# A change to a kernel

A Trainium2 kernel in raw Bass. Each change is traced through the code before it is run; then its result is given, and at the end why.

## The inputs

The reference program's inputs, by name, type and shape:

~~~text
x: float32 [4, 512, 512]
ctx_1024: float32 [4, 512, 256]
L0_xattn_in_proj_w: float32 [512, 256]
L0_xattn_conv_w: float32 [512, 1, 4]
L0_xattn_conv_b: float32 [512]
L0_xattn_x_proj_w: float32 [48, 512]
L0_xattn_dt_proj_w: float32 [512, 16]
L0_xattn_dt_proj_b: float32 [512]
L0_xattn_A_log: float32 [512, 16]
L0_xattn_D: float32 [512]
L0_ffn_gate_w: float32 [16, 512]
L0_ffn_sgate_w: float32 [1, 512]
L0_ffn_w13: float32 [16, 704, 512]
L0_ffn_w2: float32 [16, 512, 352]
L0_ffn_shared_gate_up_w: float32 [2816, 512]
L0_ffn_shared_down_w: float32 [512, 1408]
L1_xattn_in_proj_w: float32 [512, 256]
L1_xattn_conv_w: float32 [512, 4]
L1_xattn_conv_b: float32 [512]
L1_xattn_x_proj_w: float32 [48, 512]
L1_xattn_dt_proj_w: float32 [512, 16]
L1_xattn_dt_proj_b: float32 [512]
L1_xattn_A_log: float32 [512, 16]
L1_xattn_D: float32 [512]
L1_ffn_w_gate: float32 [2048, 512]
L1_ffn_w_up: float32 [2048, 512]
L1_ffn_w_down: float32 [512, 2048]
~~~

## The kernel

This version passes the check below. Parts that the changes do not touch are left out, as marked.

~~~python
import concourse.bass as bass
from concourse import mybir
from contextlib import ExitStack
F32 = mybir.dt.float32
F16 = mybir.dt.float16
BF16 = mybir.dt.bfloat16
I32 = mybir.dt.int32
U32 = mybir.dt.uint32
ALU = mybir.AluOpType
ACT = mybir.ActivationFunctionType
AX = mybir.AxisListType
ds = bass.ds
P = 128
B, L, H = 4, 512, 512
T = B * L
TT = T // P
DM = 256
DI, NS, DC, DR = 512, 16, 4, 16
KC = DI // P
HC = KC // 2
HK = H // P
E, TOPK, IE = 16, 4, 352
ISH = 1408
NSH = ISH // IE
NSTEP = T * TOPK // P + E
# ... lines 26 to 28 left out
WS = 256.0
# ... lines 30 to 33 left out
R = 4
# ... lines 35 to 38 left out
STEPS = 2 * NS
# ... lines 40 to 45 left out
    def sb(self, name, shape, dt=F32):
        return self.ctx.enter_context(self.nc.sbuf_tensor(f"{self.tag}_{name}", shape, dt))
    def ps(self, name, shape, dt=F32):
        return self.ctx.enter_context(self.nc.psum_tensor(f"{self.tag}_{name}", shape, dt))
    def sem(self, name):
        self.sems.append(self.ctx.enter_context(self.nc.semaphore(f"{self.tag}_{name}")))
        return self.sems[-1]
    def clear(self):
        with self.nc.Block() as block:
            @block.sync
            def _(sp):
                for s in self.sems:
                    sp.sem_clear(s)
# ... lines 59 to 67 stand in the diff
        self.cw = m.sb("cw", [P, KC, DC])
        self.cb = m.sb("cb", [P, KC])
        self.db = m.sb("db", [P, KC])
        self.alog = m.sb("alog", [P, KC, NS])
        self.A = m.sb("A", [P, KC, NS])
        self.Dv = m.sb("Dv", [P, KC])
        self.ident = m.sb("ident", [P, P])
        self.U = m.sb("U", [P, dbl, KC, L])
        self.dlt = m.sb("dlt", [P, dbl, KC, L])
        self.du = m.sb("du", [P, dbl, KC, L])
        self.bc3 = m.sb("bc3", [96, dbl, L], BF16)
        self.low = m.sb("low", [P, L])
        self.Cs = m.sb("Cs", [P, R, L])
        self.dA = m.sb("dA", [P, ring, HC, L])
# ... lines 82 to 87 stand in the diff
        else:
            self.acc = m.sb("acc", [P, KC, L])[:]
            self.tmp = m.sb("tmp", [P, KC, L])[:]
        self.bu = m.ps("bu", [P, HC, L])
        self.pB = m.ps("pB", [P, L])
        self.pC = m.ps("pC", [P, L]) if alone else self.pB
        self.pY = [m.ps(f"pY{k}", [P, L]) for k in range(HC)] if alone else None
        self.pw = [m.ps(f"pw{i}", [P, L]) for i in range(2)] if alone else [self.bu[:, k, :] for k in range(2)]
        self.loaded = m.sem("loaded")
        self.cx_in = m.sem("cx_in")
# ... lines 98 to 103 stand in the diff
        self.u_rdy = m.sem("u_rdy")
        self.xp_rdy = m.sem("xp_rdy")
        self.dts_rdy = m.sem("dts_rdy")
        self.bc_split = m.sem("bc_split")
        self.dtz_rdy = m.sem("dtz_rdy")
        self.ar_rdy = m.sem("ar_rdy")
# ... lines 110 to 113 left out
        self.d_step = m.sem("d_step")
# ... lines 115 to 125 left out
        self.y_dram = m.sem("y_dram")
    def load(self, sp):
        d, l = self.d, self.l
        for dst, src in [(self.ident[:], d["ident"]), (self.sel[:], d["sel"]),
                         (self.w_in[:], d[f"w_in{l}"].rearrange("(k p) n -> p k n", p=P)),
                         (self.w_x[:], d[f"w_x{l}"].rearrange("(k p) n -> p k n", p=P)),
                         (self.w_up[96:96 + DR, :], d[f"w_up{l}"]),
                         (self.cw[:], d[f"cw{l}"].rearrange("(k p) n -> p k n", p=P)),
# ... lines 134 to 143 stand in the diff
            sp.wait_ge(self.y_out, 2 * b + 2)
        else:
            sp.wait_ge(self.acc_done, (b + 1) * STEPS + R)
        sp.dma_start(y_ssm[b * L:(b + 1) * L, :].rearrange("(k p) n -> p k n", p=P),
                     self.U[:, b % self.dbl, :, :]).then_inc(self.y_dram, 16)
# ... lines 149 to 170 stand in the diff
        mm.then_inc(self.xp_rdy, 1)
    def pe_dt(self, pe, b, c):
        pe.wait_ge(self.dts_rdy, b + 1)
        if c == 1:
            pe.wait_ge(self.bc_split, 5 * (b + 1))
        if c >= 2:
            pe.wait_ge(self.ar_rdy, b * KC + c - 1)
        self.nc.tensor.matmul(self.pw[(c + 1) % 2][:], self.w_up[96:96 + DR, c * P:(c + 1) * P],
                              self.low[96:96 + DR, :], start=True, stop=True).then_inc(self.dtz_rdy, 1)
    def pe_spread_b(self, pe, b, s, n):
        pe.wait_ge(self.bu_done, s + 1)
        if not self.alone:
            pe.wait_ge(self.c_evac, s + 1)
        self.nc.tensor.matmul(self.pB[:], self.sel[:, ds(n, 1), :], self.bc3[:, b % self.dbl, :],
                              start=True, stop=True).then_inc(self.b_rdy, 1)
    def pe_spread_c(self, pe, b, s, n):
        if self.alone:
# ... lines 188 to 190 left out
        self.nc.tensor.matmul(self.pC[:], self.sel[:, ds(n + NS, 1), :], self.bc3[:, b % self.dbl, :],
                              start=True, stop=True).then_inc(self.c_rdy, 1)
    def pe_y_init(self, pe, b, half):
        if 2 * b + half > 0:
            pe.wait_ge(self.y_out, 2 * b + half)
        for k in range(HC):
            mm = self.nc.tensor.matmul(self.pY[k][:], self.diagD[:, half * HC + k, :],
                                       self.U[:, b % self.dbl, half * HC + k, :],
                                       start=True, stop=False, skip_group_check=True)
        mm.then_inc(self.y_init, 1)
    def pe_sum(self, pe, s, j, last=False):
        pe.wait_ge(self.prod_done, s + 1 + R)
        for k in range(HC):
            mm = self.nc.tensor.matmul(self.pY[k][:], self.ident[:], self.hs[:, j, k, :],
                                       start=False, stop=last, skip_group_check=True)
# ... lines 206 to 212 stand in the diff
        act.sem_inc(self.c_evac, 1)
        act.wait_ge(self.a_neg, 1)
        act.wait_ge(self.diag_rdy, KC + 1 if self.alone else 1)
    def act_conv(self, act, b, c):
        act.wait_ge(self.in_rdy, b * KC + c + 1)
        if b:
            act.wait_ge(self.d_step, 3 * b)
            if not self.alone:
# ... lines 221 to 226 stand in the diff
            act.wait_ge(self.y_dram, 16 * (b - self.dbl + 1))
        self.nc.scalar.activation(self.U[:, b % self.dbl, :, :], self.acc, ACT.Silu).then_inc(self.u_rdy, 1)
    def act_dt(self, act, b):
        act.wait_ge(self.xp_rdy, b + 1)
# ... lines 231 to 238 stand in the diff
    def act_e(self, act, b):
        act.wait_ge(self.ar_rdy, (b + 1) * KC)
        self.nc.scalar.activation(self.acc, self.acc, ACT.Exp, scale=-1.0).then_inc(self.e_rdy, 1)
    def act_ln(self, act, b):
        act.wait_ge(self.q_rdy, b + 1)
        self.nc.scalar.activation(self.tmp, self.tmp, ACT.Ln, bias=1.0).then_inc(self.ln_rdy, 1)
# ... lines 245 to 248 left out
    def act_exp(self, act, b, half, s, n, j):
        nc, q = self.nc, j % self.ring
        act.wait_ge(self.scan_done, s + 1)
        for k in range(HC):
            c = half * HC + k
            ex = nc.scalar.activation(self.dA[:, q, k, 1:L], self.dlt[:, b % self.dbl, c, 1:L], ACT.Exp,
                                      scale=self.A[:, c, ds(n, 1)])
        ex.then_inc(self.exp_rdy, 1)
    def act_y(self, act, b, half):
        act.wait_ge(self.sum_done, (2 * b + half + 1) * NS + R)
        for k in range(HC):
            cp = self.nc.scalar.copy(self.U[:, b % self.dbl, half * HC + k, :], self.pY[k][:])
# ... lines 261 to 267 stand in the diff
        nc.vector.memset(self.dA[:, :, :, 0:1], 0.0).then_inc(self.diag_rdy, 1)
        dve.sem_inc(self.bu_done, 1)
        dve.sem_inc(self.scan_done, self.ring)
    def dve_conv(self, dve, b, c):
        g, acc, cw = b * KC + c, self.acc, self.cw
        dve.wait_ge(self.conv_a, g + 1)
        for t in range(1, DC):
            if t > 1:
                dve.wait_ge(self.conv_v, 3 * g + t - 1)
            self.nc.vector.scalar_tensor_tensor(
                out=acc[:, c, t:L], in0=self.pw[c % 2][:, 0:L - t], scalar=cw[:, c, DC - 1 - t:DC - t],
                in1=acc[:, c, t:L], op0=ALU.mult, op1=ALU.add).then_inc(self.conv_v, 1)
    def dve_split(self, dve, b):
        V, q, part, rest, ps = self.nc.vector, 5 * b, self.bc3[:, b % self.dbl, :], self.low[64:96, :], self.pw[0]
# ... lines 282 to 284 left out
        V.tensor_tensor(rest, ps[64:96, :], part[64:96, :], ALU.subtract).then_inc(self.bc_split, 1)
        V.tensor_tensor(part[32:64, :], ps[32:64, :], part[32:64, :], ALU.subtract).then_inc(self.bc_split, 1)
# ... lines 287 to 289 left out
        V.tensor_tensor(part[64:96, :], rest, part[64:96, :], ALU.subtract).then_inc(self.bc_split, 1)
    def dve_t(self, dve, b):
# ... lines 292 to 295 left out
        V.tensor_tensor(self.acc, self.acc, self.tmp, ALU.subtract).then_inc(self.q_rdy, 1)
    def dve_delta(self, dve, b):
        V, D_ = self.nc.vector, self.dlt[:, b % self.dbl, :, :]
        dve.wait_ge(self.q_rdy, b + 1)
        V.tensor_tensor(D_, D_, self.acc, ALU.add).then_inc(self.d_step, 1)
        dve.wait_ge(self.d_step, 3 * b + 1)
        dve.wait_ge(self.ln_rdy, b + 1)
        V.tensor_tensor(D_, D_, self.tmp, ALU.add).then_inc(self.d_step, 1)
        dve.wait_ge(self.d_step, 3 * b + 2)
        V.tensor_tensor(self.du[:, b % self.dbl, :, :], D_, self.U[:, b % self.dbl, :, :], ALU.mult)\
         .then_inc(self.d_step, 1)
    def dve_step(self, dve, b, half, s, j):
# ... lines 308 to 310 left out
        nc.vector.tensor_tensor(self.bu[:], self.du[:, b % self.dbl, half * HC:(half + 1) * HC, :],
                                self.pB[:].unsqueeze(1).to_broadcast([P, HC, L]), ALU.mult).then_inc(self.bu_done, 1)
        if self.alone:
            dve.wait_ge(self.sum_done, s + 1)
        else:
            dve.wait_ge(self.acc_done, s + 1)
        dve.wait_ge(self.exp_rdy, s + 1)
        dve.wait_ge(self.bu_done, s + 2)
        nc.vector.tensor_tensor_scan(self.hs[:, j, :, :].rearrange("p k t -> p (k t)"),
                                     self.dA[:, q, :, :].rearrange("p k t -> p (k t)"),
                                     self.bu[:].rearrange("p k t -> p (k t)"),
# ... lines 322 to 327 stand in the diff
        U = self.U[:, b % self.dbl, :, :]
        pool.wait_ge(self.d_step, 3 * (b + 1))
        self.nc.gpsimd.tensor_tensor(U, U, self.Dv[:].unsqueeze(2).to_broadcast([P, KC, L]), ALU.mult)\
            .then_inc(self.y_init, 1)
        pool.wait_ge(self.y_init, b + 1)
    def pool_add(self, pool, b, half, s, j):
        Y = self.U[:, b % self.dbl, half * HC:(half + 1) * HC, :]
        pool.wait_ge(self.prod_done, s + 1 + R)
        pool.wait_ge(self.acc_done, s + R)
        self.nc.gpsimd.tensor_tensor(Y, Y, self.hs[:, j, :, :], ALU.add).then_inc(self.acc_done, 1)
    def pool_step(self, pool, s, j):
        pool.wait_ge(self.scan_done, s + 1 + self.ring)
        pool.wait_ge(self.c_evac, s + 2)
        self.nc.gpsimd.tensor_tensor(self.hs[:, j, :, :], self.hs[:, j, :, :],
                                     self.Cs[:, j:j + 1, :].to_broadcast([P, HC, L]), ALU.mult)\
            .then_inc(self.prod_done, 1)
def ssm_first(nc, d, X, y_ssm):
    with ExitStack() as ctx:
        m = Mem(nc, ctx, "ssm0")
        S = Ssm(nc, m, 0, d, dbl=2, ring=R, alone=True)
        NCH = 2 * B * STEPS // R
        CW = NEX * WE // NCH
        wst = m.sb("wst", [P, 2, CW])
        whi = m.sb("whi", [P, 2, CW], F16)
        wlo = m.sb("wlo", [P, 2, CW], F16)
# ... lines 353 to 358 stand in the diff
        LAG = R - 1
        with nc.Block() as block:
            @block.sync
            def _(sp):
                S.load(sp)
                S.load_ctx(sp, 0)
                def w_load(k, i):
                    sp.dma_start(wst[:, k, :], d["w_all"][:, ds(i * (2 * CW) + k * CW, CW)]).then_inc(w_in[k], 16)
                def w_store(k, i, n):
                    sp.wait_ge(lo_rdy, n)
                    sp.dma_start(d["w_hi"][:, ds(i * (2 * CW) + k * CW, CW)], whi[:, k, :]).then_inc(w_out[k], 16)
                    sp.dma_start(d["w_lo"][:, ds(i * (2 * CW) + k * CW, CW)], wlo[:, k, :]).then_inc(w_out[k], 16)
# ... lines 371 to 378 left out
                    w_store(k, NCH // 2 - 1, NCH - 1 + k)
                sp.wait_ge(x_in, 16)
                for k in range(2):
                    sp.wait_ge(w_out[k], 16 * NCH)
                sp.wait_ge(S.y_dram, 16 * B)
            @block.tensor
            def _(pe):
                S.pe_start(pe)
                def prologue(b, at):
                    if at == 0 or at == 3:
                        for c in range(2):
                            S.pe_in(pe, b, c + (2 if at else 0))
                    if at == 7:
                        S.pe_x(pe, b)
                    if at == 9 or at == 11:
                        for c in range(2):
                            S.pe_dt(pe, b, c + (2 if at == 11 else 0))
                def scan(b, half):
                    s0 = b * STEPS + half * NS
                    pe.wait_ge(S.bc_split, 5 * (b + 1))
                    for n in range(R):
                        S.pe_spread_b(pe, b, s0 + n, n)
                        S.pe_spread_c(pe, b, s0 + n, n)
                        if n == LAG:
                            S.pe_y_init(pe, b, half)
                        if b or half or n == LAG:
                            S.pe_sum(pe, s0 + n - LAG, (n - LAG) % R, last=(n == LAG - 1))
                        if b + 1 < B:
                            prologue(b + 1, n + R * half)
                    if half:
                        for n in range(R, NS):
                            S.pe_spread_b(pe, b, s0 + n, n)
                            S.pe_spread_c(pe, b, s0 + n, n)
                            S.pe_sum(pe, s0 + n - LAG, (n - LAG) % R)
                            if b + 1 < B:
                                prologue(b + 1, n + R)
                        return
                    with pe.Fori(1, NS // R) as i:
                        for j in range(R):
                            S.pe_spread_b(pe, b, R * i + (s0 + j), R * i + j)
                            S.pe_spread_c(pe, b, R * i + (s0 + j), R * i + j)
                            S.pe_sum(pe, R * i + (s0 + j - LAG), (j - LAG) % R)
# ... lines 421 to 423 left out
                for b in range(B):
                    scan(b, 0)
                    scan(b, 1)
                for n in range(LAG):
                    S.pe_sum(pe, B * STEPS - LAG + n, (n - LAG) % R, last=(n == LAG - 1))
            @block.scalar
            def _(act):
                S.act_start(act)
# ... lines 432 to 444 stand in the diff
                        S.act_e(act, b)
                    if at == 14:
                        S.act_ln(act, b)
                def hi(k, i):
                    act.wait_ge(w_in[k], 16 * i + 16)
# ... lines 450 to 455 stand in the diff
                    for n in range(R):
                        S.act_c(act, s0 + n, n)
                        S.act_exp(act, b, half, s0 + n, n, n)
                        if n == LAG - 1 and (b or half):
                            S.act_y(act, b - 1 + half, 1 - half)
                            if not half:
                                S.store_y(act, y_ssm, b - 1)
                        if n % 2 == 0:
                            hi(n // 2, s0 // R)
                        if b + 1 < B:
                            prologue(b + 1, n + R * half)
                    if half:
                        for n in range(R, NS):
                            S.act_c(act, s0 + n, n % R)
                            S.act_exp(act, b, half, s0 + n, n, n % R)
                            if n % 2 == 0:
                                hi(n % R // 2, (s0 + n) // R)
                            if b + 1 < B:
                                prologue(b + 1, n + R)
                        return
                    with act.Fori(1, NS // R) as i:
                        for j in range(R):
                            S.act_c(act, R * i + (s0 + j), j)
                            S.act_exp(act, b, half, R * i + (s0 + j), R * i + j, j)
                            if j % 2 == 0:
                                hi(j // 2, i + s0 // R)
                for at in range(AT):
                    prologue(0, at)
                for b in range(B):
                    scan(b, 0)
                    scan(b, 1)
                S.act_y(act, B - 1, 1)
                S.store_y(act, y_ssm, B - 1)
            @block.vector
# ... lines 490 to 532 stand in the diff
                    scan(b, 0)
                    scan(b, 1)
# ... lines 535 to 545 stand in the diff
        m = Mem(nc, ctx, f"gate{l}")
        ident = m.sb("ident", [P, P])
        Y = m.sb("Y", [P, TT, L])
        xT = m.sb("xT", [P, 4, HK, P])
        st = m.sb("st", [P, 2, TT, 6])
        mv = m.sb("mv", [P, TT, 2])
# ... lines 552 to 555 left out
        G = m.sb("G", [P, TT, L])
# ... lines 557 to 561 left out
        loaded = m.sem("loaded")
        y_in = [m.sem(f"y_in{i}") for i in range(B)]
# ... lines 564 to 579 left out
        with nc.Block() as block:
            @block.sync
            def _(sp):
                sp.dma_start(ident[:], d["ident"]).then_inc(loaded, 16)
                if l == 0:
                    sp.dma_start(wr[:], d["w_router"].rearrange("(k p) n -> p k n", p=P)).then_inc(loaded, 16)
# ... lines 586 to 592 left out
            def _(dve):
# ... lines 594 to 602 left out
                nc.vector.scalar_tensor_tensor(out=nmr[:, 0, :], in0=mv[:, :, 0], scalar=-1.0, in1=rstd[:, 0, :],
                                               op0=ALU.mult, op1=ALU.mult).then_inc(ln_rdy, 1)
# ... lines 605 to 618 left out
                def layernorm(b):
# ... lines 620 to 623 left out
                    nc.vector.scalar_tensor_tensor(out=nmr[:, 1, own], in0=r["mv"][:, own, 0], scalar=-1.0,
                                                   in1=rstd[:, 1, own], op0=ALU.mult, op1=ALU.mult).then_inc(ln_rdy, 1)
                    dve.wait_ge(ln_rdy, b + 2)
                    for c in range(KC):
# ... lines 628 to 631 left out
                        nc.vector.tensor_scalar(xn[:, i % 4, :], X[:, i, :], rstd[:, 1, i:i + 1], nmr[:, 1, i:i + 1],
                                                ALU.mult, ALU.add).then_inc(xn_rdy, 1)
                add(0)
                add(1)
                for b in range(B):
                    if l == 0:
                        layernorm(b)
                    if b + 2 < B:
                        add(b + 2)
            @block.scalar
            def _(act):
                for b in range(B):
# ... lines 644 to 647 left out
                nc.scalar.activation(sd[:, 0, :], mv[:, :, 1], ACT.Sqrt, bias=eps[:]).then_inc(sd_rdy, 1)
                act.wait_ge(ln_rdy, 1)
                for i in range(TT):
                    nc.scalar.activation(G[:, i, :], X[:, i, :], ACT.Silu, bias=nmr[:, 0, i:i + 1],
                                         scale=rstd[:, 0, i:i + 1]).then_inc(g_rdy, 1)
                def second(b):
                    own = slice(b * KC, (b + 1) * KC)
                    act.wait_ge(mv_rdy, TT + (b + 1) * KC)
                    nc.scalar.activation(sd[:, 1, own], r["mv"][:, own, 1], ACT.Sqrt, bias=eps[:]).then_inc(sd_rdy, 1)
# ... lines 657 to 663 left out
                if l == 0:
                    second(0)
                    second(1)
                    for b in range(B):
                        evac(b)
                        if b + 2 < B:
# ... lines 670 to 673 left out
            def _(pool):
                for i in range(TT):
                    pool.wait_ge(y_in[i // KC], 16)
                    pool.wait_ge(g_rdy, i + 1)
                    nc.gpsimd.tensor_tensor(Y[:, i, :], Y[:, i, :], G[:, i, :], ALU.mult).then_inc(yg_rdy, 1)
            @block.tensor
            def _(pe):
                pe.wait_ge(loaded, NLOAD)
# ... lines 682 to 690 left out
                def router(b):
# ... lines 692 to 699 left out
                    for t in range(KC):
                        i = b * KC + t
                        pe.wait_ge(xT_rdy, i + 1)
                        for k in range(HK):
                            mm = nc.tensor.matmul(plog[:, i, 0:E + 1], xT[:, i % 4, k, :], wr[:, k, :],
                                                  start=(k == 0), stop=(k == HK - 1))
                        mm.then_inc(lg_rdy, 1)
                y_transpose(0)
                y_transpose(1)
                for b in range(B):
                    if b + 2 < B:
# ... lines 711 to 714 left out
def routing(nc, d, r):
    with ExitStack() as ctx:
# ... lines 717 to 753 left out
        loaded = m.sem("loaded")
# ... lines 755 to 762 left out
        with nc.Block() as block:
            @block.sync
            def _(sp):
                for dst, n in [(tri, "tri"), (ones, "ones"), (e_of, "e_of"), (thr, "thr"), (col, "col"), (tok, "tok")]:
                    sp.dma_start(dst[:], d[n]).then_inc(loaded, 16)
                sp.dma_start(turn[:], d["turn"]).then_inc(loaded, 16)
                sp.dma_start(r["first"][:], d["first"]).then_inc(loaded, 16)
                sp.dma_start(r["tab"][:], d["tab"]).then_inc(loaded, 16)
# ... lines 771 to 776 left out
            def _(dve):
# ... lines 778 to 784 left out
                dve.wait_ge(loaded, 144)
                own(V.reduce_max(mx[:], logit, AX.X))
                V.tensor_tensor(ex[:], logit, mx[:].unsqueeze(2).to_broadcast([P, TT, E]), ALU.subtract).then_inc(mx_rdy, 1)
# ... lines 788 to 790 left out
                own(V.tensor_tensor(ex[:], ex[:], ri[:].unsqueeze(2).to_broadcast([P, TT, E]), ALU.mult))
# ... lines 792 to 798 left out
                for k in range(TOPK):
                    q = V.tensor_tensor(oh[:, k, :, :], e_of[:].unsqueeze(1).to_broadcast([P, TT, E]),
                                        idf[:, :, k:k + 1].to_broadcast([P, TT, E]), ALU.is_equal)
# ... lines 802 to 811 left out
                own(V.tensor_tensor(cmp[:], off[:, TT, :].unsqueeze(2).to_broadcast([P, E, TT]),
                                    thr[:].unsqueeze(1).to_broadcast([P, E, TT]), ALU.is_gt))
                own(V.reduce_sum(nt[:], cmp[:], AX.X))
                own(V.tensor_scalar(nt[:], nt[:], 1.0, None, ALU.max))
                own(V.tensor_tensor_scan(incl[:], one_e[:], nt[:], 0.0, ALU.mult, ALU.add))
                own(V.tensor_tensor(start[:], incl[:], nt[:], ALU.subtract))
                own(V.scalar_tensor_tensor(out=base[:], in0=start[:].unsqueeze(1).to_broadcast([P, TT, E]), scalar=float(P),
                                           in1=off[:, 0:TT, :], op0=ALU.mult, op1=ALU.add))
                own(V.tensor_tensor(base[:], base[:], pr_[:].rearrange("p (t e) -> p t e", e=E), ALU.add))
                for k in range(TOPK):
                    q = V.tensor_tensor(oh[:, k, :, :], oh[:, k, :, :], base[:], ALU.mult)
# ... lines 823 to 832 left out
                for g in range(TT * TOPK):
# ... lines 834 to 837 left out
                    V.tensor_scalar(ohs[:, g % 4, :], col[:, 0:NSTEP], stf[:, i, k:k + 1], tok[:, i:i + 1],
                                    ALU.is_equal, ALU.mult).then_inc(oh_rdy, 1)
                own(V.tensor_tensor(scm[:], start[0:1, :].unsqueeze(1).to_broadcast([1, NSTEP, E]),
                                    col[0:1, 0:NSTEP].unsqueeze(2).to_broadcast([1, NSTEP, E]), ALU.is_le))
# ... lines 842 to 844 left out
                own(V.tensor_tensor(scm[:], scm[:], turn[:].unsqueeze(1).to_broadcast([1, NSTEP, E]), ALU.mult))
# ... lines 846 to 852 left out
            def _(pe):
                pe.wait_ge(loaded, 144)
# ... lines 855 to 863 left out
def experts_and_ssm(nc, d, r, X, y_ssm):
    with ExitStack() as ctx:
        m = Mem(nc, ctx, "moe")
        S = Ssm(nc, m, 1, d, dbl=1, ring=2, alone=False)
# ... lines 868 to 884 left out
        py = m.ps("py", [P, H])
        w_in = m.sem("w_in")
# ... lines 887 to 905 left out
        PRO = 4
        PER = PRO + STEPS
        assert B * PER == NALL
        def halves(eng, one, b, h):
            g0, s0 = b * PER + PRO + h * NS, b * STEPS + h * NS
            change = g0 + R - 2 < NA <= g0 + NS - 3
            for n in range(NS if change else R):
                one(h, g0 + n, (g0 + n) // 2, s0 + n, (s0 + n) // 2, n, n % R, g0 + n - 2 >= NA)
            if change:
                return
            with eng.Fori(1, NS // R) as i:
                for j in range(R):
                    one(h, R * i + (g0 + j), (R // 2) * i + (g0 + j) // 2, R * i + (s0 + j),
                        (R // 2) * i + (s0 + j) // 2, R * i + j, j, g0 + R - 2 >= NA)
        with nc.Block() as block:
            @block.sync
            def _(sp):
                S.load(sp)
                S.load_ctx(sp, 0)
                for n in range(NEX):
# ... lines 926 to 932 left out
                    for W, src in ((Wh, d["w_hi"]), (Wl, d["w_lo"])):
                        sp.dma_start(W[:, n % WR, :], src[:, e * WE:(e + 1) * WE]).then_inc(w_in, 16)
                    sp.wait_ge(w_in, 32 * (n + 1))
                    sp.sem_inc(w_rdy, 1)
                sp.wait_ge(S.y_dram, 16 * B)
            @block.gpsimd
            def _(pool):
# ... lines 940 to 952 left out
                for b in range(B):
                    def one(half, g, g2, s, p, n, j, routed):
                        if not isinstance(g, int) or g + 2 < NALL:
                            ahead(g, j % 2)
                        if isinstance(n, int) and s == b * STEPS:
                            S.pool_y_init(pool, b)
                        if not (isinstance(n, int) and s == b * STEPS):
                            last = 0 if isinstance(n, int) and n == 0 else half
# ... lines 961 to 972 left out
            def _(pe):
# ... lines 974 to 984 left out
                def down(g):
# ... lines 986 to 989 left out
                    for q, (_, n) in enumerate(ICH):
                        for z, (ht, W) in enumerate(((hth, Wh), (hth, Wl), (htl, Wh))):
                            mm = nc.tensor.matmul(py[:], ht[0:n, q, :], w_of(W, w, n, o + q * H, H),
                                                  start=(q == 0 and z == 0), stop=(q == 2 and z == 2))
                    mm.then_inc(y_rdy, 1)
# ... lines 995 to 1001 left out
                def up(g):
# ... lines 1003 to 1006 left out
                    for k in range(HK):
                        for xt, W, z in ((xth, Wh, 0), (xth, Wl, 1), (xtl, Wh, 2)):
                            for ps, o in ((pg, 0), (pu, IE)):
                                mm = nc.tensor.matmul(ps[:], xt[:, k, :], w_of(W, w, P, k * 2 * IE + o, IE),
                                                      start=(k == 0 and z == 0), stop=(k == HK - 1 and z == 2))
                    mm.then_inc(gu_rdy, 1)
# ... lines 1013 to 1054 left out
            def _(act):
                def x_hi(g):
                    act.wait_ge(tx_rdy, g + 1)
                    nc.scalar.activation(xth[:], px[:], ACT.Copy, scale=XS).then_inc(xh_rdy, 1)
# ... lines 1059 to 1062 left out
                def tanh(g):
                    act.wait_ge(gu_rdy, g + 1)
                    nc.scalar.activation(sg[:], pg[:], ACT.Tanh, scale=0.5 / (XS * WS)).then_inc(sg_rdy, 1)
# ... lines 1066 to 1075 left out
                for b in range(B):
# ... lines 1077 to 1102 left out
                    def one(h, g, g2, s, p, n, j, routed):
                        x_hi(g)
                        if isinstance(n, int) and s == b * STEPS:
                            act.wait_ge(S.d_step, 3 * (b + 1))
# ... lines 1107 to 1118 left out
            def _(dve):
                def x_lo(g):
                    dve.wait_ge(xh_rdy, g + 1)
                    nc.vector.scalar_tensor_tensor(out=xtl[:], in0=px[:], scalar=XS, in1=xth[:],
                                                   op0=ALU.mult, op1=ALU.subtract).then_inc(xl_rdy, 1)
# ... lines 1124 to 1128 left out
                def silu_up(g):
                    dve.wait_ge(sg_rdy, g + 1)
                    nc.vector.scalar_tensor_tensor(out=sg[:], in0=sg[:], scalar=1.0, in1=pg[:],
                                                   op0=ALU.add, op1=ALU.mult).then_inc(gt_rdy, 1)
                    dve.wait_ge(gt_rdy, g + 1)
                    nc.vector.scalar_tensor_tensor(out=hh[:], in0=pu[:], scalar=0.5 * HS / (XS * WS) ** 2, in1=sg[:],
                                                   op0=ALU.mult, op1=ALU.mult).then_inc(hh_rdy, 1)
                def y(g, g2, j, routed):
# ... lines 1137 to 1139 left out
                    if routed:
                        if not isinstance(g, int) or g >= NA + 2:
                            dve.wait_ge(y_st[j], 16 * g2 - 16 * (NA // 2))
                        nc.vector.tensor_scalar(yo[:, j, :], py[:], 1.0 / (HS * WS), None, ALU.mult).then_inc(py_read, 1)
# ... lines 1144 to 1147 left out
                    nc.vector.scalar_tensor_tensor(out=xs, in0=py[:], scalar=sigs[:, ds(t, 1)], in1=xs,
                                                   op0=ALU.mult, op1=ALU.add).then_inc(py_read, 1)
                def y_before(g, g2, j, routed):
                    if not isinstance(g, int) or g >= 2:
                        y(g - 2, g2 - 1, j, routed)
                nc.vector.tensor_scalar(sigs[:], r["sig"][:], 1.0 / (HS * WS), None, ALU.mult).then_inc(sg_scl, 1)
                S.dve_start(dve)
                dve.wait_ge(sg_scl, 1)
                for b in range(B):
                    for at in range(PRO):
# ... lines 1158 to 1160 left out
                        if at == 0:
                            S.dve_conv(dve, b, 0)
                            S.dve_conv(dve, b, 1)
                        if at == 1:
                            S.dve_conv(dve, b, 2)
                            S.dve_conv(dve, b, 3)
# ... lines 1167 to 1174 left out
                    def one(half, g, g2, s, p, n, j, routed):
                        x_lo(g)
                        if isinstance(n, int) and s == b * STEPS:
                            dve.wait_ge(S.d_step, 3 * (b + 1))
# ... lines 1179 to 1190 left out
def combine(nc, d, r, X, Wq, wsc):
    with ExitStack() as ctx:
        m = Mem(nc, ctx, "comb")
        NR = 8
        NP = 3 * 4
        yr = m.sb("yr", [P, NR, H])
        W = m.sb("W", [P, NP, IF])
# ... lines 1198 to 1205 left out
        w_in = [m.sem(f"w_in{i}") for i in range(NP)]
# ... lines 1207 to 1217 left out
        with nc.Block() as block:
            @block.sync
            def _(sp):
                sp.dma_start(ones[:], d["ones"]).then_inc(ones_in, 16)
                for n in range(NP):
                    dst = W[:, n, :] if n < 8 else W[:, n, :].rearrange("p (k n) -> p k n", k=4)
                    sp.dma_start(dst, src[n]).then_inc(w_in[n], 16)
# ... lines 1225 to 1239 left out
            def _(act):
                def up(n):
                    nc.scalar.activation(W[:, n, :], W[:, n, :], ACT.Identity, bias=rnd[:, 0:1],
                                         scale=inv[:, n // 4:n // 4 + 1]).then_inc(up_rdy, 1)
# ... lines 1244 to 1246 left out
                for n in range(NP):
# ... lines 1248 to 1250 left out
                    nc.scalar.activation(Wq[n // 4][:, n % 4, :], W[:, n, :], ACT.Identity,
                                         bias=rnd[:, 1:2]).then_inc(wq_rdy, 1)
            @block.vector
            def _(dve):
# ... lines 1255 to 1257 left out
                def magnitude(n):
                    dve.wait_ge(w_in[n], 16)
# ... lines 1260 to 1264 left out
                def scales():
                    dve.wait_ge(all_rdy, 1)
                    V.tensor_scalar(wsc[:], pa[:, 0:3], 1.0 / (H * IF), EPS, ALU.mult, ALU.add).then_inc(sc_rdy, 1)
# ... lines 1268 to 1272 left out
                for g in range(TT * TOPK):
# ... lines 1274 to 1277 left out
                    V.scalar_tensor_tensor(out=X[:, i, :], in0=yr[:, g % NR, :], scalar=r["w8"][:, i, k:k + 1],
                                           in1=X[:, i, :], op0=ALU.mult, op1=ALU.add).then_inc(used, 1)
# ... lines 1280 to 1288 left out
def quant_ffn(nc, d, r, X, Wq, wsc, out):
    with ExitStack() as ctx:
# ... lines 1291 to 1311 left out
        loaded = m.sem("loaded")
# ... lines 1313 to 1335 left out
        with nc.Block() as block:
            @block.sync
            def _(sp):
                sp.dma_start(ident[:], d["ident_bf"]).then_inc(loaded, 16)
# ... lines 1340 to 1344 left out
            def _(dve):
# ... lines 1346 to 1355 left out
                V.scalar_tensor_tensor(out=nmr[:], in0=mv[:, :, 0], scalar=-1.0, in1=rstd[:], op0=ALU.mult,
                                       op1=ALU.mult).then_inc(ln_rdy, 1)
                def x_scale(i):
# ... lines 1359 to 1361 left out
                    own(V.tensor_scalar(s[:, 1:2], s[:, 0:1], 1.0 / 127.0, EPS, ALU.mult, ALU.add))
                    V.tensor_scalar(s[:, 3:4], s[:, 1:2], wsc[:, 0:1], None, ALU.mult)
                    V.tensor_scalar(s[:, 4:5], s[:, 1:2], wsc[:, 1:2], None, ALU.mult)
                    V.reciprocal(s[:, 2:3], s[:, 1:2]).then_inc(xs_rdy, 1)
                def add(i):
                    dve.wait_ge(dn_rdy, i + 1)
                    V.scalar_tensor_tensor(out=X[:, i, :], in0=pd[:], scalar=sh[:, i, 3:4], in1=X[:, i, :],
                                           op0=ALU.mult, op1=ALU.add).then_inc(x_rdy, 1)
                x_scale(0)
                x_scale(1)
                for i in range(TT):
                    dve.wait_ge(xs_rdy, i + 1)
                    for f in range(FC):
                        g, own_f = i * FC + f, gg[:, i % 2, f * 512:(f + 1) * 512]
                        dve.wait_ge(sg_rdy, g + 1)
                        V.scalar_tensor_tensor(out=own_f, in0=pu[g % 2][:], scalar=sx[:, i, 4:5], in1=own_f,
                                               op0=ALU.mult, op1=ALU.mult).then_inc(gh_rdy, 1)
# ... lines 1379 to 1384 left out
                    own(V.tensor_scalar(s[:, 1:2], s[:, 0:1], 1.0 / 127.0, EPS, ALU.mult, ALU.add))
                    V.tensor_scalar(s[:, 3:4], s[:, 1:2], wsc[:, 2:3], None, ALU.mult)
# ... lines 1387 to 1400 left out
            def _(act):
                act.wait_ge(eps_rdy, 1)
                nc.scalar.activation(sd[:], mv[:, :, 1], ACT.Sqrt, bias=eps[:]).then_inc(sd_rdy, 1)
                act.wait_ge(ln_rdy, 1)
                def layernorm(i):
                    if i >= 2:
                        act.wait_ge(xq_rdy, i - 1)
                    nc.scalar.activation(xn[:, i % 2, :], X[:, i, :], ACT.Identity, bias=nmr[:, i:i + 1],
                                         scale=rstd[:, i:i + 1]).then_inc(xn_rdy, 1)
                def x_round(i):
# ... lines 1411 to 1413 left out
                    nc.scalar.activation(xi, xi, ACT.Identity, bias=rnd[:], scale=sx[:, i, 2:3]).then_inc(xr_rdy, 1)
# ... lines 1415 to 1425 left out
                for i in range(TT):
                    for f in range(FC):
# ... lines 1428 to 1431 left out
                        nc.scalar.activation(gg[:, i % 2, f * 512:(f + 1) * 512], pg[g % 2][:], ACT.Silu,
                                             scale=sx[:, i, 3:4]).then_inc(sg_rdy, 1)
# ... lines 1434 to 1442 left out
                    for a in range(2):
                        half = gg[:, i % 2, a * IF // 2:(a + 1) * IF // 2]
                        nc.scalar.activation(half, half, ACT.Identity, bias=rnd[:], scale=sh[:, i, 2:3]).then_inc(rnd_rdy, 1)
# ... lines 1446 to 1456 left out
            def _(pe):
                pe.wait_ge(loaded, 16)
# ... lines 1459 to 1475 left out
                def down(i):
                    if i:
                        pe.wait_ge(x_rdy, i)
                    for k in range(FK):
                        if k % 8 == 0:
                            pe.wait_ge(hqT_rdy, 2 * i + k // 8 + 1)
                        mm = nc.tensor.matmul(pd[:], hqT[:, i % 2, k, :], Wq[2][:, k // 4, (k % 4) * H:(k % 4 + 1) * H],
                                              start=(k == 0), stop=(k == FK - 1))
                    mm.then_inc(dn_rdy, 1)
                x_transpose(0)
                for i in range(TT):
                    pe.wait_ge(xqT_rdy, i + 1)
                    for f in range(FC):
# ... lines 1489 to 1491 left out
                        for ps, w in ((pg, 0), (pu, 1)):
                            for k in range(HK):
                                mm = nc.tensor.matmul(ps[g % 2][:], xqT[:, i % 2, k, :], Wq[w][:, k, f * 512:(f + 1) * 512],
                                                      start=(k == 0), stop=(k == HK - 1))
                        mm.then_inc(gu_rdy, 1)
# ... lines 1497 to 1505 left out
def bass_program(nc, d, out):
# ... lines 1507 to 1509 left out
    y_ssm = nc.dram_tensor("y_ssm", (T, L), F32).ap()
    with ExitStack() as ctx:
# ... lines 1512 to 1514 left out
        r = {
            "xn_d": nc.dram_tensor("xn_d", (T, H), F32).ap(),
# ... lines 1517 to 1534 left out
def layouts(inputs):
# ... lines 1536 to 1539 left out
    d = {
        "x": c(a["x"].reshape(T, H)),
        "ctxT": c(a["ctx_1024"].reshape(T, DM).T),
# ... lines 1543 to 1546 left out
    d.update({
# ... lines 1548 to 1556 left out
        "tab": np.array([[g // TT + 1, g // TT % WR, g % TT] if g < NA else [0] * 3
                         for g in range(NALL)], np.int32).T.copy()[None],
        "w_router": c(np.concatenate([a["L0_ffn_gate_w"], a["L0_ffn_sgate_w"]], 0).T),
        "w_all": w_all(a),
        "w_gate": c(a["L1_ffn_w_gate"].T),
        "w_up": c(a["L1_ffn_w_up"].T),
        "w_down": c(a["L1_ffn_w_down"].T),
    })
    for l in range(2):
        w = {k[len(f"L{l}_xattn_"):]: v for k, v in a.items() if k.startswith(f"L{l}_xattn_")}
        xp = w["x_proj_w"]
        d[f"w_in{l}"] = c(w["in_proj_w"].T)
# ... lines 1569 to 1574 stand in the diff
        d[f"alog{l}"] = c(w["A_log"])
    return d
def w_all(a):
    import numpy as np
    w13 = [*a["L0_ffn_w13"], *a["L0_ffn_shared_gate_up_w"].reshape(2, NSH, IE, H).transpose(1, 0, 2, 3)]
    w2 = [*a["L0_ffn_w2"], *a["L0_ffn_shared_down_w"].reshape(H, NSH, IE).transpose(1, 0, 2)]
    w = np.zeros((P, NEX, 2 * IE * HK + 3 * H), np.float32)
    for e in range(NEX):
        up = w13[e].reshape(2 * IE, HK, P).transpose(2, 1, 0)
        w[:, e, :HK * 2 * IE] = up.reshape(P, HK * 2 * IE)
        down = np.zeros((3 * P, H), np.float32)
        down[:IE] = w2[e].T
        w[:, e, HK * 2 * IE:] = down.reshape(3, P, H).transpose(1, 0, 2).reshape(P, 3 * H)
    return w.reshape(P, NEX * WE)
def kernel(**inputs):
# ... lines 1590 to 1596 left out
    out = nc.dram_tensor("out_0_dram", (T, H), F32, kind="ExternalOutput").ap()
    bass_program(nc, aps, out)
    r = run_bass_kernel_spmd(nc, [arrays], core_ids=[0])
    return r.results[0]["out_0_dram"].reshape(B, L, H)
~~~

## The check

Each version is built for the chip and then run in the instruction-level simulator with its race detector on. The run must end, and the outputs must be finite and agree with the reference within bounds. A version can fail by a data race, a semaphore race, a deadlock, NaN or inf, wrong values, a read of memory that it has not written, or a refusal by the build. The simulator fills memory that was never written with NaN and refuses most reads of bytes that still belong to an earlier tile.

## Change 1, to the kernel above

~~~diff
--- before.py
+++ after.py
@@ -59,9 +59,11 @@
 class Ssm:
     def __init__(self, nc, m, l, d, dbl, ring, alone):
         self.alone = alone
+        self.nload = 176 if alone else 160
+        self.nu = KC if alone else 1
         self.nc, self.l, self.d, self.dbl, self.ring = nc, l, d, dbl, ring
         self.sel = m.sb("sel", [96, 2 * NS, P], BF16)
-        self.cx = m.sb("cx", [P, 2, L])
+        self.cx = m.sb("cx", [P, 2, DC - 1 + L])
         self.w_in = m.sb("w_in", [P, 2, DI])
         self.w_x = m.sb("w_x", [P, KC, 96 + DR])
         self.w_up = m.sb("w_up", [P, DI])
@@ -82,6 +84,8 @@
         self.hs = m.sb("hs", [P, R, HC, L])
         if alone:
             self.diagD = m.sb("diagD", [P, KC, P])
+            self.w4 = m.sb("w4", [P, 2, DC, DI])
+            self.cwb = self.hs[:, 0:2, :, :].rearrange("p a b t -> p (a b) t")
         if not alone:
             self.acc = self.hs[:, 0:2, :, :].rearrange("p a b t -> p (a b) t")
             self.tmp = self.hs[:, 2:4, :, :].rearrange("p a b t -> p (a b) t")
@@ -98,6 +102,8 @@
         self.a_exp = m.sem("a_exp")
         self.a_neg = m.sem("a_neg")
         self.diag_rdy = m.sem("diag_rdy")
+        self.w4_rdy = m.sem("w4_rdy")
+        self.cx_pad = m.sem("cx_pad")
         self.in_rdy = m.sem("in_rdy")
         self.conv_a = m.sem("conv_a")
         self.conv_v = m.sem("conv_v")
@@ -134,10 +140,12 @@
                          (self.cb[:], d[f"cb{l}"]), (self.db[:], d[f"db{l}"]), (self.Dv[:], d[f"D{l}"]),
                          (self.alog[:], d[f"alog{l}"].rearrange("(k p) n -> p k n", p=P))]:
             sp.dma_start(dst, src).then_inc(self.loaded, 16)
+        if self.alone:
+            sp.dma_start(self.cwb, d[f"cwt{l}"].unsqueeze(0).to_broadcast([P, DC, DI])).then_inc(self.loaded, 16)
     def load_ctx(self, sp, b):
         if b:
             sp.wait_ge(self.in_rdy, KC * b)
-        sp.dma_start(self.cx[:], self.d["ctxT"].rearrange("(k p) n -> p k n", p=P)[:, :, b * L:(b + 1) * L])\
+        sp.dma_start(self.cx[:, :, DC - 1:], self.d["ctxT"].rearrange("(k p) n -> p k n", p=P)[:, :, b * L:(b + 1) * L])\
           .then_inc(self.cx_in, 16)
     def store_y(self, sp, y_ssm, b):
         if self.alone:
@@ -149,22 +157,30 @@
     def pe_start(self, pe):
         if self.alone:
             pe.sem_inc(self.sum_done, R)
-        pe.wait_ge(self.loaded, 160)
+            pe.wait_ge(self.cx_pad, 1)
+            pe.wait_ge(self.w4_rdy, 2)
+        pe.wait_ge(self.loaded, self.nload)
     def pe_in(self, pe, b, c):
         nc, g = self.nc, b * KC + c
         pe.wait_ge(self.cx_in, 16 * (b + 1))
         if c >= 2:
-            pe.wait_ge(self.conv_v, 3 * (g - 1))
+            pe.wait_ge(self.u_rdy, g - 1) if self.alone else pe.wait_ge(self.conv_v, 3 * (g - 1))
         elif b:
             pe.wait_ge(self.ar_rdy, b * KC)
             if not self.alone:
                 pe.wait_ge(self.scan_done, b * STEPS + self.ring)
-        for k in range(2):
-            mm = nc.tensor.matmul(self.pw[c % 2][:], self.w_in[:, k, c * P:(c + 1) * P], self.cx[:, k, :],
-                                  start=(k == 0), stop=(k == 1))
+        if self.alone:
+            for k in range(2):
+                for t in range(DC):
+                    mm = nc.tensor.matmul(self.pw[c % 2][:], self.w4[:, k, t, c * P:(c + 1) * P], self.cx[:, k, t:t + L],
+                                          start=(k == 0 and t == 0), stop=(k == 1 and t == DC - 1))
+        else:
+            for k in range(2):
+                mm = nc.tensor.matmul(self.pw[c % 2][:], self.w_in[:, k, c * P:(c + 1) * P], self.cx[:, k, DC - 1:],
+                                      start=(k == 0), stop=(k == 1))
         mm.then_inc(self.in_rdy, 1)
     def pe_x(self, pe, b):
-        pe.wait_ge(self.u_rdy, b + 1)
+        pe.wait_ge(self.u_rdy, (b + 1) * self.nu)
         for c in range(KC):
             mm = self.nc.tensor.matmul(self.pw[0][0:96 + DR, :], self.w_x[:, c, :], self.U[:, b % self.dbl, c, :],
                                        start=(c == 0), stop=(c == KC - 1))
@@ -206,7 +222,7 @@
         mm.then_inc(self.sum_done, 1)
     def act_start(self, act):
         nc = self.nc
-        act.wait_ge(self.loaded, 160)
+        act.wait_ge(self.loaded, self.nload)
         nc.scalar.activation(self.alog[:], self.alog[:], ACT.Exp).then_inc(self.a_exp, 1)
         act.wait_ge(self.a_exp, 1)
         nc.scalar.activation(self.A[:], self.alog[:], ACT.Copy, scale=-1.0).then_inc(self.a_neg, 1)
@@ -221,6 +237,12 @@
                 act.wait_ge(self.acc_done, b * STEPS + R)
         self.nc.scalar.activation(self.acc[:, c, :], self.pw[c % 2][:], ACT.Identity,
                                   bias=self.cb[:, c:c + 1], scale=self.cw[:, c, DC - 1:DC]).then_inc(self.conv_a, 1)
+    def act_u_chunk(self, act, b, c):
+        act.wait_ge(self.in_rdy, b * KC + c + 1)
+        if b >= self.dbl:
+            act.wait_ge(self.y_dram, 16 * (b - self.dbl + 1))
+        self.nc.scalar.activation(self.U[:, b % self.dbl, c, :], self.pw[c % 2][:], ACT.Silu,
+                                  bias=self.cb[:, c:c + 1]).then_inc(self.u_rdy, 1)
     def act_u(self, act, b):
         act.wait_ge(self.conv_v, 3 * KC * (b + 1))
         if b >= self.dbl:
@@ -231,8 +253,10 @@
         self.nc.scalar.copy(self.low[96:96 + DR, :], self.pw[0][96:96 + DR, :]).then_inc(self.dts_rdy, 1)
     def act_z(self, act, b, c):
         nc = self.nc
-        act.wait_ge(self.u_rdy, b + 1)
+        act.wait_ge(self.u_rdy, (b + 1) * self.nu)
         act.wait_ge(self.dtz_rdy, b * KC + c + 1)
+        if b and self.alone:
+            act.wait_ge(self.d_step, 3 * b)
         nc.scalar.activation(self.acc[:, c, :], self.pw[(c + 1) % 2][:], ACT.Abs, bias=self.db[:, c:c + 1])
         nc.scalar.activation(self.dlt[:, b % self.dbl, c, :], self.pw[(c + 1) % 2][:], ACT.Relu,
                              bias=self.db[:, c:c + 1]).then_inc(self.ar_rdy, 1)
@@ -261,7 +285,10 @@
         cp.then_inc(self.y_out, 1)
     def dve_start(self, dve):
         nc = self.nc
-        dve.wait_ge(self.loaded, 160)
+        dve.wait_ge(self.loaded, self.nload)
+        if self.alone:
+            nc.vector.tensor_tensor(self.w4[:, 0, :, :], self.w_in[:, 0:1, :].to_broadcast([P, DC, DI]), self.cwb,
+                                    ALU.mult).then_inc(self.w4_rdy, 1)
         for c in range(KC if self.alone else 0):
             nc.vector.tensor_scalar(self.diagD[:, c, :], self.ident[:], self.Dv[:, c:c + 1], None,
                                     ALU.mult).then_inc(self.diag_rdy, 1)
@@ -322,6 +349,11 @@
                                      0.0, ALU.mult, ALU.add).then_inc(self.scan_done, 1)
     def pool_start(self, pool):
         pool.sem_inc(self.prod_done, R)
+        if self.alone:
+            self.nc.gpsimd.memset(self.cx[:, :, 0:DC - 1], 0.0).then_inc(self.cx_pad, 1)
+            pool.wait_ge(self.loaded, self.nload)
+            self.nc.gpsimd.tensor_tensor(self.w4[:, 1, :, :], self.w_in[:, 1:2, :].to_broadcast([P, DC, DI]), self.cwb,
+                                         ALU.mult).then_inc(self.w4_rdy, 1)
         if not self.alone:
             pool.sem_inc(self.acc_done, R)
     def pool_y_init(self, pool, b):
@@ -353,6 +385,7 @@
         x_in = m.sem("x_in")
         w_in = [m.sem(f"w_in{i}") for i in range(2)]
         hi_rdy = m.sem("hi_rdy")
+        ws_rdy = m.sem("ws_rdy")
         lo_rdy = m.sem("lo_rdy")
         w_out = [m.sem(f"w_out{i}") for i in range(2)]
         AT = 16
@@ -432,13 +465,11 @@
                 def prologue(b, at):
                     for c in range(2):
                         if at == 1 or at == 4:
-                            S.act_conv(act, b, c + (2 if at == 4 else 0))
+                            S.act_u_chunk(act, b, c + (2 if at == 4 else 0))
                         if at == 4 and c == 1 and b + 1 < B:
                             S.load_ctx(act, b + 1)
                         if at == 10 or at == 12:
                             S.act_z(act, b, c + (2 if at == 12 else 0))
-                    if at == 6:
-                        S.act_u(act, b)
                     if at == 8:
                         S.act_dt(act, b)
                     if at == 12:
@@ -450,6 +481,8 @@
                     if not isinstance(i, int) or i:
                         act.wait_ge(w_out[k], 32 * i)
                     nc.scalar.activation(whi[:, k, :], wst[:, k, :], ACT.Copy, scale=WS).then_inc(hi_rdy, 1)
+                    act.wait_ge(hi_rdy, 2 * i + (k + 1))
+                    nc.scalar.activation(wst[:, k, :], wst[:, k, :], ACT.Copy, scale=WS).then_inc(ws_rdy, 1)
                 def scan(b, half):
                     s0 = b * STEPS + half * NS
                     act.wait_ge(S.d_step, 3 * (b + 1))
@@ -490,43 +523,28 @@
             def _(dve):
                 S.dve_start(dve)
                 def prologue(b, at):
-                    if at == 2 or at == 5:
-                        for c in range(2):
-                            S.dve_conv(dve, b, c + (2 if at == 5 else 0))
                     if at == 8:
                         S.dve_split(dve, b)
                     if at == 13:
                         S.dve_t(dve, b)
                     if at == 15:
                         S.dve_delta(dve, b)
-                def lo(k, i):
-                    dve.wait_ge(hi_rdy, 2 * i + (k + 1))
-                    if not isinstance(i, int) or i:
-                        dve.wait_ge(w_out[k], 32 * i)
-                    nc.vector.scalar_tensor_tensor(out=wlo[:, k, :], in0=wst[:, k, :], scalar=WS, in1=whi[:, k, :],
-                                                   op0=ALU.mult, op1=ALU.subtract).then_inc(lo_rdy, 1)
                 def scan(b, half):
                     s0 = b * STEPS + half * NS
                     dve.wait_ge(S.d_step, 3 * (b + 1))
                     for n in range(R):
                         S.dve_step(dve, b, half, s0 + n, n)
-                        if n % 2:
-                            lo(n // 2, s0 // R)
                         if b + 1 < B:
                             prologue(b + 1, n + R * half)
                     if half:
                         for n in range(R, NS):
                             S.dve_step(dve, b, half, s0 + n, n % R)
-                            if n % 2:
-                                lo(n % R // 2, (s0 + n) // R)
                             if b + 1 < B:
                                 prologue(b + 1, n + R)
                         return
                     with dve.Fori(1, NS // R) as i:
                         for j in range(R):
                             S.dve_step(dve, b, half, R * i + (s0 + j), j)
-                            if j % 2:
-                                lo(j // 2, i + s0 // R)
                 for at in range(AT):
                     prologue(0, at)
                 for b in range(B):
@@ -535,11 +553,20 @@
             @block.gpsimd
             def _(pool):
                 S.pool_start(pool)
+                def lo(k, i):
+                    pool.wait_ge(ws_rdy, 2 * i + (k + 1))
+                    if not isinstance(i, int) or i:
+                        pool.wait_ge(w_out[k], 32 * i)
+                    nc.gpsimd.tensor_tensor(wlo[:, k, :], wst[:, k, :], whi[:, k, :], ALU.subtract).then_inc(lo_rdy, 1)
                 for n in range(R):
                     S.pool_step(pool, n, n)
+                    if n % 2:
+                        lo(n // 2, 0)
                 with pool.Fori(1, B * STEPS // R) as i:
                     for j in range(R):
                         S.pool_step(pool, R * i + j, j)
+                        if j % 2:
+                            lo(j // 2, i)
         m.clear()
 def gate(nc, l, d, X, y_ssm, r):
     with ExitStack() as ctx:
@@ -1569,6 +1596,7 @@
         d[f"w_x{l}"] = c(np.concatenate([xp[DR:]] * 3 + [xp[:DR]], 0).T)
         d[f"w_up{l}"] = c(w["dt_proj_w"].T)
         d[f"cw{l}"] = c(w["conv_w"].reshape(DI, DC))
+        d[f"cwt{l}"] = c(w["conv_w"].reshape(DI, DC).T)
         d[f"cb{l}"] = c(w["conv_b"].reshape(KC, P).T)
         d[f"db{l}"] = c(w["dt_proj_b"].reshape(KC, P).T)
         d[f"D{l}"] = c(w["D"].reshape(KC, P).T)
~~~

### Trace

1. Hunks in order.
 - `__init__`: `nload` 176/160, `nu` 4/1, `cx` widened to [P,2,515]; new `w4` [P,2,4,512], and `cwb` aliasing `hs[:,0:2]`.
 - Semaphores: `w4_rdy`, `cx_pad`.
 - `load`: an eleventh DMA into `cwb`. `load_ctx`: the destination starts at column 3.
 - `pe_start`, `pe_in`, `pe_x`: new waits, eight matmuls per chunk on `w4`, `u_rdy` counted per chunk.
 - `act_start`, `act_u_chunk`, `act_z`: Silu straight from `pw[c%2]` to `U`, and a new `d_step` wait.
 - `dve_start`, `pool_start`: build `w4[:,0]` and `w4[:,1]`; memset of the `cx` pad.
 - `ssm_first`: `ws_rdy`; the ACT prologue calls `act_u_chunk` at slots 1 and 4 instead of conv at 1 and 4 and `act_u` at 6; `hi` gains an in-place scale of `wst`; the DVE conv and `lo` are removed; `lo` is put on Pool.
 - `layouts`: `cwt{l}`.

2. Load count. The list is ident, sel, w_in, w_x, w_up, cw, cb, db, Dv, alog: ten DMAs, 160. With `cwb` there are eleven, 176 = `nload` for alone. The other instance keeps 160. The counts are equal.

3. `cwb` shape and lifetime. `hs[:,0:2]` is [P,2,2,512], regrouped to [P,4,512], and the source is [4,512] broadcast over partitions. Could the first scan overwrite it before Pool's read? The scan waits on `bu_done` and `exp_rdy`. The `bu` product needs the PE spread, and PE begins with `pe.wait_ge(self.w4_rdy, 2)`, which includes both readers. DVE and Pool read it only after `loaded` 176. Safe.

4. Convolution arithmetic. Tap t reads `cx[:, k, t:t + L]`; column 3+l holds x[l], so tap t sees x[l+t-3]. The old code used tap DC-1 at shift 0 and tap DC-1-t at shift t, which is the same weighting. The zero pad is written by Pool, and `cx_pad` is awaited by PE. DMAs write columns 3 and up only. The start flag falls on the first of eight matmuls only, the stop on the last. Each output is 512 fp32, one bank. The bias is added inside the Silu. Values agree.

5. Space in `ssm_first`, bytes per partition:
 - sel 8192, cx 4120, w_in 4096, w_x 1792, w_up 2048, small constants 1136: 21384.
 - U, dlt, du 49152: 70536. bc3 and low 4096: 74632. Cs 8192: 82824.
 - dA and hs 32768: 115592. diagD 2048: 117640. w4 16384: 134024. acc and tmp 16384: 150408.
 - CW = 20*4352/64 = 1360, so wst 10880 and whi, wlo 5440 each: 172168.
 - `X`, if [P,16,512] fp32, 32768: 204936.
 The Trainium skill's SBUF page gives about 208 KiB usable, 212992. That leaves about 8,000. No overflow is shown.

6. PSUM reuse of `pw`. For b=0: c=2 waits `u_rdy` 1 (chunk 0 read from pw0), c=3 waits `u_rdy` 2. For b=1, g=6 waits 5, g=7 waits 6, with four increments per batch: right. c=0,1 of b>=1 wait `ar_rdy` 4b, after the last `act_z` reads. `pe_x` waits 4(b+1), after chunk 3 has read pw1 and chunk 2 has read pw0. No collision.

7. `act_z` overwrites `acc`, which the previous batch's `dve_delta` reads. The former conv waited `d_step` 3b; the new wait `act.wait_ge(self.d_step, 3 * b)` replaces it. ACT has no later `acc` or `tmp` write ahead of that.

8. Weight split. ACT writes whi, waits `hi_rdy` 2i+k+1, scales `wst` in place and increments `ws_rdy`. Pool waits the same count of `ws_rdy`, waits the old stores through `w_out`, and subtracts SBUF operands only, which Pool can do. `lo_rdy` stays in order k=0,1. The store waits `lo_rdy`; the reload lines are left out. The Pool order of steps and `lo` matches 32 trips of four.

9. Does the moved Silu wait for something ACT has not yet issued? The line is `if b >= self.dbl: act.wait_ge(self.y_dram, 16 * (b - self.dbl + 1))`, with dbl=2. Previously this sat in `act_u`, at slot 6. Now it is in slots 1 and 4. Who increments `y_dram`? Only `store_y`, and in `ssm_first` it is called through ACT: `S.store_y(act, y_ssm, b - 1)` at `n == LAG - 1` when `not half`, LAG-1 = 2, and once more at the end.

10. ACT's program by hand.
 - `prologue(0, at)`, b=0: no `y_dram` wait.
 - `scan(0,0)` and `scan(0,1)` run the prologue for batch 1: 1 >= 2 is false, no wait. At `scan(0,1)`, n=2, `act_y(0,0)` runs; `if not half` excludes a store. `y_dram` = 0.
 - `scan(1,0)`, n=0: act_c, act_exp, hi, prologue(2,0), which does nothing on ACT.
 - n=1: act_c, act_exp; n is neither LAG-1 nor even; then `prologue(2, 1 + 4*0)`, so at=1 and `act_u_chunk(act, 2, 0)`. It waits `in_rdy` 9, which PE can give at n=0 (`ar_rdy` 8 is met). Then it waits `y_dram` >= 16*(2-2+1) = 16.
 - n=2 would be the first trip to issue `act_y(0,1)` and `store_y` for batch 0.
 The wait for 16 stands in ACT's stream before the only DMA that could raise `y_dram` from 0.

11. Could another queue supply it? SP only waits, `sp.wait_ge(S.y_dram, 16 * B)`. Pool, PE and DVE never touch `y_dram` in this phase. ACT's sequence is in order, so nothing later in it is issued past the wait. In the old order slot 6 is `scan(1,1)` n=2, after the store at `scan(1,0)` n=2; that distance is gone. PE, DVE and Pool then starve on `c_evac` and `exp_rdy`. The hang does not depend on timing.

12. Weighing. Loads, aliases, tap arithmetic, banks and the weight pipeline are consistent, and no race is visible before the stall. The certain fault is ACT waiting at batch 1, half 0, n=1 for its own store at n=2. The forecast is that the run stops there in a deadlock. The remaining doubt is space held by the unseen allocations.

Verdict before the run: it deadlocks (chance of passing: 3 in 100).

### Result

The version deadlocked.

~~~text
DeadlockException: Deadlock detected!
simulate(): machine quiescent with 24 timeline(s) still parked — deadlock:
  Core 0: ACT waits for an instruction of its own.
  The program has branches, so an instruction said to be still to come may never run.
  Core 0: ACT is stuck at I-1739 (Activation, kernel.py:244): ssm0_y_dram (Sem132) is 0 and must be >= 16. ACT I-1753 (DMACopy, kernel.py:155) would add 16, but comes 10 instructions after this wait, on the same engine; 3 more instructions would add to it.
  Core 0: DVE is stuck at I-2939 (EventSemaphore, just before kernel.py:346): ssm0_exp_rdy (Sem124) is 34 and must be >= 35. ACT I-1748 (Activation, kernel.py:278) would add 1, but comes 7 instructions after I-1739, where ACT is stuck; 69 more instructions would add to it.
  Core 0: SP is stuck at I-31062 (FusedRegOps, just before kernel.py:402): ss
~~~

## Trying a fix

Step 10 found it: ACT I-1739 needs `ssm0_y_dram` at 16, while I-1753, ten instructions later on ACT, is the first store. Chunks 0 and 1 must follow that store; slot 2 does, still ahead of PE's slot 3, and keeps the `y_dram` guard on `U`.

~~~diff
--- before.py
+++ after.py
@@ -465,5 +465,5 @@
                 def prologue(b, at):
                     for c in range(2):
-                        if at == 1 or at == 4:
+                        if at == 2 or at == 4:
                             S.act_u_chunk(act, b, c + (2 if at == 4 else 0))
                         if at == 4 and c == 1 and b + 1 < B:
~~~

At n = 2 of `scan(b, 0)`, `act_y` and `store_y` for batch b - 1 precede `prologue(b + 1, 2)`, so its wait for 16 * b counts only issued stores. PE's chunk 2 waits on `u_rdy` at slot 3, after ACT's slot 2. Counts and space are unchanged. The remaining risk is a fault in later batches or the second layer, which the stall hid; the printed waits show none. Chance of passing: 88 in 100.

The patched version passed the check.

The run confirms that with chunks 0 and 1 at slot 2 the program ends and its outputs agree with the reference; the patched version was not run on a chip. The patch cures the fault: the guard on `U` stays, and its wait now follows the store. It gives up one slot of the earlier start of chunks 0 and 1; chunks 2 and 3 stay at slot 4. The forecast's feared hidden fault did not show.

## Why change 1 failed

The deciding rule comes from the code and the message: an in-order stream cannot wait for its own later instruction. Before the change the wait sat in `act_u` at slot 6, behind the store. A chip would hang too (not run): the store needs `y_out` 2, whose second increment comes from `act_y(0,1)`, queued behind the stuck activation, and the Trainium skill's TensorE and PSUM pages call ScalarE's queue strict FIFO.

The trace in hindsight. Steps 9 to 11 decided it, and step 10 reached the exact instruction. The recount of step 5 gives 204936 and about 8,000 left, and CW is 1360. The result settles the space doubt: the version built and ran. The patched version bears out the alias, tap, bank and weight-split steps, as far as the check sees. Step 8 rested partly on the left-out reload lines, step 5 on the unseen allocation of `X`, and step 11 partly on the left-out waits of `pe_spread_c`. One clause of step 11 is wrong for Pool, though nothing turns on it: Pool has no wait on `exp_rdy`, and at s=34 `pool_step` stops at its wait on `scan_done`, which only the stuck DVE scan would raise, before it comes to its wait on `c_evac`.

To carry over. When a change moves work, together with its buffer-free wait, to an earlier slot of a software pipeline, find every instruction that increments that semaphore and check that none of the needed ones stands later on the waiting engine, or depends through another engine on an instruction that does. Begin at the first batch where the guard becomes true, here b=2.
